# A change to a kernel

A Trainium2 kernel in Tile for eight cores. Each change is traced through the code before it is run; then its result is given, and at the end why.

## The inputs

From the reference program:

~~~python
kernel_name = 'mk_seq_preln_d2_jaxref_r8_fc35a2'
~~~

The reference program's inputs, by name, type and shape, before any split over the cores:

~~~text
L0_attn_x: bfloat16 [16, 256, 256]
L0_attn_wq: bfloat16 [256, 256]
L0_attn_wk: bfloat16 [256, 256]
L0_attn_wv: bfloat16 [256, 256]
L0_attn_wo: bfloat16 [256, 256]
L0_ffn_w_gate_up: bfloat16 [2048, 256]
L0_ffn_w_down: bfloat16 [256, 1024]
L1_attn_Wq: bfloat16 [256, 256]
L1_attn_bq: bfloat16 [256]
L1_attn_Wk: bfloat16 [256, 64]
L1_attn_bk: bfloat16 [64]
L1_attn_Wv: bfloat16 [256, 64]
L1_attn_bv: bfloat16 [64]
L1_attn_Wo: bfloat16 [64, 256]
L1_attn_bo: bfloat16 [256]
L1_ffn_Wg: bfloat16 [8, 256]
L1_ffn_W1: bfloat16 [8, 176, 256]
L1_ffn_W2: bfloat16 [8, 176, 256]
L1_ffn_W3: bfloat16 [8, 256, 176]
~~~

## The kernel

This version passes the check below.

~~~python
from contextlib import nullcontext
import numpy as np
import ml_dtypes
from concourse import bass, mybir
F32 = mybir.dt.float32
BF16 = mybir.dt.bfloat16
ALU = mybir.AluOpType
ACTF = mybir.ActivationFunctionType
AX = mybir.AxisListType
LAG = 1
LO, HI = 1e-30, 1e30
WARM = 13
FILL = (12, 0, 0)
KEEP = 0
SPLIT = 6
ACCB = ((2, 5), ())
HEAD = 3
TANH = set()
KDT = F32
def input_shard_spec():
    return {"L0_attn_x": (("core_a", "core_b", "hbm"), None, None)}
def _consts():
    ident = np.eye(128)
    r = np.arange(128)
    dup = ((r[:, None] // 32 == r[None, :] // 32) & (r[:, None] % 16 == r[None, :] % 16)).astype(np.float64)
    inv = 1.0 / 10000.0 ** (np.arange(8) * 2.0 / 16)
    ang = np.arange(256)[None, :] * inv[r % 8][:, None]
    rr = (r % 32)[:, None]
    cs = np.where(rr < 16, np.cos(ang), np.where(rr < 24, -np.sin(ang), np.sin(ang)))
    mneg = np.where(r[None, :] <= r[:, None], 0.0, -30000.0)
    c1 = np.concatenate([ident, dup, cs, mneg], axis=1)
    sel8 = np.zeros((8, 128))
    for i in range(128):
        sel8[i // 16, i] = 0.5
    ones = np.ones((8, 256))
    c2 = np.concatenate([sel8, ones], axis=1)
    return c1.astype(ml_dtypes.bfloat16), c2.astype(ml_dtypes.bfloat16)
def kernel(tc, ins, outs):
    nc = tc.nc
    out = outs[0]
    c1_np, c2_np = _consts()
    c1_d = nc.inline_tensor(c1_np, name="kc1")
    c2_d = nc.inline_tensor(c2_np, name="kc2")
    V, S, G, T = nc.vector, nc.scalar, nc.gpsimd, nc.tensor
    with tc.sbuf_pool(name="w", bufs=1) as wp, tc.sbuf_pool(name="a", bufs=5) as ap, \
            tc.sbuf_pool(name="h", bufs=2) as hp, \
            tc.psum_pool(name="pa", bufs=2) as pa_, tc.psum_pool(name="pc", bufs=1) as pc:
        kept = {}
        def keep_(shape, dt, name):
            if name not in kept:
                kept[name] = wp.tile(shape, dt, name=name)
            return kept[name]
        def wt_(s, shape, dt=F32):
            return pc.tile(shape, dt, name=f"w{s}")
        def st_(s, shape, dt=F32):
            return pa_.tile(shape, dt, name=f"s{s}")
        def acc_(s, shape):
            return pc.tile(shape, F32, name=f"acc{s}")
        xin = [keep_([128, 2, 256], BF16, name=f"xin{s}") for s in range(2)]
        def load(name, shape, src, eng):
            t = keep_(shape, BF16, name=name)
            eng.dma_start(out=t[:], in_=src)
            return t
        def load_w(key, cols, eng):
            return load("w_" + key, [128, 2, cols], ins[key].rearrange("(k p) c -> p k c", p=128), eng)
        xsrc = lambda s: ins["L0_attn_x"][s].rearrange("(t p) d -> p t d", p=128)
        nc.sync.dma_start(out=xin[0][:], in_=xsrc(0))
        wq = load_w("L0_attn_wq", 256, nc.scalar)
        nc.sync.dma_start(out=xin[1][:], in_=xsrc(1))
        wk = load_w("L0_attn_wk", 256, nc.scalar)
        wv = load_w("L0_attn_wv", 256, nc.sync)
        c1 = load("c1", [128, 640], c1_d[:, :], nc.scalar)
        wo = load_w("L0_attn_wo", 256, nc.sync)
        ident = c1[:, 0:128]
        dup = c1[:, 128:256]
        cs = c1[:, 256:512]
        mneg = c1[:, 512:640]
        wz = keep_([128, 512], BF16, name="wz")
        V.memset(wz[:], 0.0)
        wd = keep_([128, 1], F32, name="wd")
        S.activation(out=wd[:], in_=wz[:, 0:1], func=ACTF.Exp)
        pz = acc_(1, [128, 512])
        for _ in range(WARM):
            T.matmul(pz[:], wz[:, 0:128], wz[:], start=True, stop=True)
        nhalf = keep_([128, 2], F32, name="nhalf")
        G.memset(nhalf[:], -0.5)
        vaug = []
        for s in range(2):
            a = keep_([128, 2, 16, 17], BF16, name=f"va0_{s}")
            G.memset(a[:, :, :, 16:17], 1.0)
            b = keep_([128, 2, 4, 17], BF16, name=f"va1_{s}")
            G.memset(b[:, :, :, 16:17], 1.0)
            vaug.append((a, b))
        ones = keep_([128, 128], BF16, name="ones")
        G.memset(ones[:], 1.0)
        nms = []
        for s in range(2):
            nms.append([])
            for i in range(2):
                t = keep_([128, 2, 128], BF16, name=f"nm{s}{i}")
                G.memset(t[:], 0.0)
                nms[s].append(t)
        def pad_l0(w, name):
            t = keep_([128, 2, 4, 128], BF16, name=name)
            tv = t[:].rearrange("p k g (j r) -> p (k g j) r", r=32)
            nv = w[:].rearrange("p k (h i) -> p (k h) i", i=16)
            V.tensor_copy(out=tv[:, :, 0:16], in_=nv)
            V.tensor_copy(out=tv[:, :, 16:24], in_=nv[:, :, 8:16])
            V.tensor_copy(out=tv[:, :, 24:32], in_=nv[:, :, 0:8])
            return t
        W = {}
        def prep0():
            W["q0"] = pad_l0(wq, "wqp")
            W["k0"] = pad_l0(wk, "wkp")
        def prep_ffn():
            W["guT"] = keep_([128, 2, 2048], BF16, name="wguT")
            nc.sync.dma_start_transpose(out=W["guT"][:], in_=ins["L0_ffn_w_gate_up"][:, :])
            W["dT"] = keep_([128, 8, 256], BF16, name="wdT")
            nc.sync.dma_start_transpose(out=W["dT"][:], in_=ins["L0_ffn_w_down"][:, :])
        def prep_l1_loads():
            W["l1q"] = load_w("L1_attn_Wq", 256, nc.sync)
            W["l1k"] = load_w("L1_attn_Wk", 64, nc.sync)
            W["l1v"] = load_w("L1_attn_Wv", 64, nc.sync)
            W["l1o"] = load("l1o", [64, 256], ins["L1_attn_Wo"][:, :], nc.sync)
            bias = keep_([1, 640], BF16, name="bias")
            for key, lo, n in (("bq", 0, 256), ("bk", 256, 64), ("bo", 384, 256)):
                nc.sync.dma_start(out=bias[0:1, lo:lo + n], in_=ins["L1_attn_" + key][None, :])
            W["bias"] = bias
            W["bvc"] = load("bvc", [64, 1], ins["L1_attn_bv"][:, None], nc.sync)
            W["wg8"] = load("wg8", [8, 256], ins["L1_ffn_Wg"][:, :], nc.sync)
        def prep_w3_loads():
            w3n = keep_([128, 2, 8, 176], BF16, name="w3n")
            for k in range(2):
                nc.sync.dma_start(out=w3n[:, k], in_=ins["L1_ffn_W3"][:, k * 128:(k + 1) * 128, :].rearrange("e d h -> d e h"))
            W["w3n"] = w3n
        def prep_moe_loads():
            for i in (1, 2):
                W[f"w{i}T"] = keep_([128, 2, 1408], BF16, name=f"w{i}T")
                nc.sync.dma_start_transpose(out=W[f"w{i}T"][:], in_=ins[f"L1_ffn_W{i}"].rearrange("e h d -> (e h) d"))
        def prep_w3():
            w3p = keep_([128, 2, 11, 8, 16], BF16, name="w3p")
            W["w3T"] = keep_([128, 11, 256], BF16, name="w3T")
            for k in range(2):
                for e in range(0, 8, 2):
                    cp = G.tensor_copy if (k, e) < (1, 4) else V.tensor_copy
                    if (k, e) == (1, 4):
                        while ("rope", 0, 2) not in W:
                            yield 0.3
                    with tc.issue_after(W["rope", 0, 2].ins) if (k, e) >= (1, 4) else nullcontext():
                      cp(out=w3p[:, k, :, e:e + 2].rearrange("p c e q -> p e c q"),
                         in_=W["w3n"][:, k, e:e + 2].rearrange("p e (q c) -> p e c q", q=16))
                nc.sync.dma_start_transpose(out=W["w3T"][:, :, k * 128:(k + 1) * 128], in_=w3p[:, k].rearrange("p c e q -> p (c e q)"))
        def prep_moe():
            yield 0
            W["wgT"] = keep_([128, 2, 8], BF16, name="wgT")
            pg = wt_(1, [128, 2, 256], BF16)
            for k in range(2):
                T.transpose(pg[:, k, 0:8], W["wg8"][:, k * 128:(k + 1) * 128], ident[0:8, 0:8])
            V.tensor_copy(out=W["wgT"][:], in_=pg[:, :, 0:8])
            pw = wt_(1, [128, 8])
            for k in range(2):
                T.matmul(pw[:], ones[:], W["wgT"][:, k, :], start=(k == 0), stop=(k == 1))
            W["wsum"] = keep_([128, 8], F32, name="wsum")
            V.tensor_copy(out=W["wsum"][:], in_=pw[:])
        def make_idf():
            W["idf"] = keep_([128, 128], F32, name="idf")
            with tc.issue_after(W["pow"].ins):
                G.tensor_copy(out=W["idf"][:], in_=ident)
        def pad_l1(src, dst, f=1.0):
            sv = src.rearrange("p h (i a) -> p h a i", a=2)
            d0 = dst[:, :, 0:16].rearrange("p h (a i) -> p h a i", a=2)
            for o, i in ((d0, sv), (dst[:, :, 16:24], sv[:, :, 1, :]), (dst[:, :, 24:32], sv[:, :, 0, :])):
                if f == 1.0:
                    G.tensor_copy(out=o, in_=i)
                else:
                    G.tensor_scalar_mul(o, i, f)
        def gsum(src, n, P, name):
            v = src.rearrange("p h (g d) -> p h g d", g=4)
            a = keep_([P, n, 16], F32, name=name + "a")
            b = keep_([P, n, 16], F32, name=name + "b")
            G.tensor_add(out=a[:], in0=v[:, :, 0, :], in1=v[:, :, 1, :])
            G.tensor_add(out=b[:], in0=v[:, :, 2, :], in1=v[:, :, 3, :])
            G.tensor_add(out=a[:], in0=a[:], in1=b[:])
            return a
        def prep_l1():
            l1qs = gsum(W["l1q"][:].rearrange("p k (h c) -> p (k h) c", c=64), 8, 128, "l1qs")
            W["q1"] = keep_([128, 2, 128], BF16, name="l1qp")
            pad_l1(l1qs[:], W["q1"][:].rearrange("p k (h r) -> p (k h) r", r=32), 0.25)
            yield 1
            W["k1"] = keep_([128, 2, 128], BF16, name="l1kp")
            pad_l1(W["l1k"][:].rearrange("p k (h c) -> p (k h) c", c=16), W["k1"][:].rearrange("p k (h r) -> p (k h) r", r=32))
            yield 1
            bias = W["bias"]
            bqs = gsum(bias[0:1, 0:256].rearrange("p (h c) -> p h c", c=64), 4, 1, "bqs")
            W["bq"] = keep_([1, 128], BF16, name="bqp")
            pad_l1(bqs[:], W["bq"][:].rearrange("p (h r) -> p h r", r=32), 0.25)
            yield 1
            W["bk"] = keep_([1, 128], BF16, name="bkp")
            pad_l1(bias[0:1, 256:320].rearrange("p (h c) -> p h c", c=16), W["bk"][:].rearrange("p (h r) -> p h r", r=32))
            bvr = keep_([64, 128], BF16, name="bvr")
            G.tensor_copy(out=bvr[:], in_=W["bvc"][:].to_broadcast([64, 128]))
            yield 1
            one = W["c2"][0:1, 128:384]
            pb = wt_(1, [128, 2])
            T.matmul(pb[:, 0:1], W["bq"][0:1, :], one[:, 0:1], start=True, stop=True)
            T.matmul(pb[:, 1:2], W["bk"][0:1, :], one[:, 0:1], start=True, stop=True)
            W["bcol"] = keep_([128, 2], F32, name="bcol")
            V.tensor_copy(out=W["bcol"][:], in_=pb[:])
            pcv = wt_(1, [128, 256])
            T.matmul(pcv[:], bvr[:], W["l1o"][:], start=True, stop=False)
            T.matmul(pcv[:], one[:, 0:128], bias[0:1, 384:640], start=False, stop=True)
            W["cvec"] = keep_([128, 256], F32, name="cvec")
            V.tensor_copy(out=W["cvec"][:], in_=pcv[:])
        wo_mm, order = {}, {}
        def fill(s, n, after):
            if n:
                pz = acc_(s, [128, 512])
                with tc.issue_after(after.ins):
                    for _ in range(n):
                        T.matmul(pz[:, 0:256], wz[:, 0:128], wz[:, 0:256], start=True, stop=True)
        def resid_stats(s, res, parts, x, stats):
            lst = [ap.tile([128, 6], F32, name=f"lnst{t}") for t in range(2)]
            lve = ap.tile([128, 2], F32, name="lnve")
            lmv = ap.tile([128, 2, 2], F32, name="lnmv")
            lrs = ap.tile([128, 2], F32, name="lnrs")
            for t in range(2):
                if parts is not None:
                    V.tensor_add(out=res[:, t, :], in0=parts[t], in1=x[:, t, :])
                with tc.issue_after(order[0].ins) if s == 1 and 0 in order and parts is not None else nullcontext():
                    V.bn_stats(out=lst[t][:], in_=res[:, t, :])
            if parts is None:
                lv = [ap.tile([128, 1], F32, name=f"lnv{t}") for t in range(2)]
                lm = [ap.tile([128, 2], F32, name=f"lnm{t}") for t in range(2)]
                lr = [ap.tile([128, 1], F32, name=f"lnr{t}") for t in range(2)]
                for t in range(2):
                    V.bn_aggr(out=lm[t][:], in_=lst[t][:])
                    V.tensor_scalar_add(lv[t][:], lm[t][:, 1:2], 1e-5)
                    W["pow"] = G.tensor_tensor(out=lr[t][:], in0=lv[t][:], in1=nhalf[:, 0:1], op=ALU.pow)
                stats[:] = list(zip(lm, lr))
                return
            for t in range(2):
                V.bn_aggr(out=lmv[:, t, :], in_=lst[t][:])
            order[s] = V.tensor_scalar_add(lve[:], lmv[:, :, 1], 1e-5)
            W["pow"] = G.tensor_tensor(out=lrs[:], in0=lve[:], in1=nhalf[:], op=ALU.pow)
            stats[:] = [(lmv[:, t, :], lrs[:, t:t + 1]) for t in range(2)]
        def transp(s, src, name):
            ps = wt_(s, [128, 2, 256], BF16)
            for t in range(2):
                for k in range(2):
                    T.transpose(ps[:, k, t * 128:(t + 1) * 128], src[:, t, k * 128:(k + 1) * 128], ident)
            dst = ap.tile([128, 2, 256], BF16, name=name, bufs=2)
            acts[s] = S.copy(out=dst[:], in_=ps[:])
            return dst
        def layernorm_T(s, x, st, xnT=None):
            xn = ap.tile([128, 2, 256], BF16, name="xn")
            ps = wt_(s, [128, 2, 256], BF16)
            xnT = ap.tile([128, 2, 256], BF16, name="xnT") if xnT is None else xnT
            for t in range(2):
                mv, rs = st[t]
                order[s] = V.tensor_scalar(xn[:, t, :], x[:, t, :], mv[:, 0:1], rs[:, 0:1], ALU.subtract, ALU.mult)
                for k in range(2):
                    T.transpose(ps[:, k, t * 128:(t + 1) * 128], xn[:, t, k * 128:(k + 1) * 128], ident)
                S.copy(out=xnT[:, :, t * 128:(t + 1) * 128], in_=ps[:, :, t * 128:(t + 1) * 128])
            return xnT
        BLK = ((0, 0, 0), (128, 128, 0), (256, 128, 128))
        acts, count = {}, {}
        def preload(func, key=None):
            if key is not None:
                count[key] = count.get(key, 0) + 1
                if count[key] % 2:
                    return
            d = ap.tile([128, 1], F32, name="wd2")
            with tc.issue_after(acts[0].ins), tc.issue_after(acts[1].ins):
                S.activation(out=d[:], in_=wz[:, 0:1], func=func)
        def heads1(s, st, va, at):
            qk, kd, _ = st
            po = acc_(s, [128, 2, 4, 17])
            ps, pt = {}, {}
            def score(h):
                r0 = h * 32
                p = ps[h] = st_(s, [128, 384])
                for _ in range(KEEP):
                    T.matmul(p[:], wz[:, 0:128], wz[:, 0:384], start=True, stop=True)
                for lo, n, q0 in ((0, 128, 0), (128, 256, 128)):
                    T.matmul(p[:, lo:lo + n], qk[r0:r0 + 32, 0, q0:q0 + 128], kd[r0:r0 + 32, 0:n],
                             start=(lo == 0), stop=False, skip_group_check=True)
                for lo in (0, 256):
                    T.matmul(p[:, lo:lo + 128], ident, mneg, start=False, stop=True, skip_group_check=True)
            def soft(h):
                p = ps[h]
                nm = [ap.tile([128, 1], F32, name=f"nm{s}{t}") for t in range(2)]
                e = pt[h] = ap.tile([128, 384], BF16, name=f"pt{s}")
                for t, lo, n in ((0, 0, 128), (1, 128, 256)):
                    V.tensor_reduce(out=nm[t][:], in_=p[:, lo:lo + n], axis=AX.X, op=ALU.max, negate=True)
                for t, lo, n in ((0, 0, 128), (1, 128, 256)):
                    acts[s] = S.activation(out=e[:, lo:lo + n], in_=p[:, lo:lo + n], func=ACTF.Exp, bias=nm[t][:])
            def value(h):
                pp = wt_(s, [128, 384], BF16)
                for lo in (0, 128, 256):
                    T.transpose(pp[:, lo:lo + 128], pt[h][:, lo:lo + 128], ident)
                e = ap.tile([128, 384], BF16, name=f"ptT{s}")
                if h in (1, 3):
                    V.tensor_copy(out=e[:], in_=pp[:])
                else:
                    acts[s] = S.copy(out=e[:], in_=pp[:])
                T.matmul(po[:, 0, h, :], e[:, 0:128], va[:, 0, h, :], start=True, stop=True)
                T.matmul(po[:, 1, h, :], e[:, 128:256], va[:, 0, h, :], start=True, stop=False)
                T.matmul(po[:, 1, h, :], e[:, 256:384], va[:, 1, h, :], start=False, stop=True)
            score(0)
            yield 0.5
            score(1)
            for h in range(4):
                soft(h)
                yield 0.5
                if h + 2 < 4:
                    score(h + 2)
                value(h)
                yield 0.5
            if s == 1:
                preload(ACTF.Silu)
            rec = ap.tile([128, 2, 4], F32, name="rec1")
            V.reciprocal(rec[:], po[:, :, :, 16])
            V.tensor_mul(out=at[:, :, 0:64].rearrange("p t (h c) -> p t h c", c=16), in0=po[:, :, :, 0:16],
                         in1=rec[:, :, :, None].to_broadcast([128, 2, 4, 16]))
        def attention(x, s, l1, res, ln, use_max=True):
            nh = 4 if l1 else 16
            ng = nh // 4
            va = vaug[s][1 if l1 else 0]
            xnT = layernorm_T(s, x, ln)
            if l1:
                xb = ap.tile([128, 2, 256], F32, name="xb", bufs=2)
                with tc.issue_after(W["pow"].ins):
                    for t in range(2):
                        G.tensor_add(out=xb[:, t, :], in0=x[:, t, :], in1=W["cvec"][:])
            yield 4
            st = {}
            def front_a(g):
                pqk = wt_(s, [128, 2, 256])
                for i, w in enumerate((W["q1"], W["k1"]) if l1 else (W["q0"], W["k0"])):
                    for k in range(2):
                        lw = w[:, k, :] if l1 else w[:, k, g, :]
                        T.matmul(pqk[:, i, :], lw, xnT[:, k, :], start=(k == 0), stop=(k == 1))
                qk = ap.tile([128, 2, 256], BF16, name=f"qk{s}")
                if l1:
                    for i in (1, 0):
                        V.scalar_tensor_tensor(qk[:, i, :], pqk[:, i, :], W["bcol"][:, i:i + 1], cs, ALU.add, ALU.mult)
                else:
                    W["rope", s, g] = V.tensor_mul(out=qk[:], in0=pqk[:], in1=cs[:, None, :].to_broadcast([128, 2, 256]))
                st[g] = [qk, None, None]
            def front_b(g):
                pkd = wt_(s, [128, 256], KDT)
                T.matmul(pkd[:], dup, st[g][0][:, 1, :], start=True, stop=True)
                kd = ap.tile([128, 256], BF16, name=f"kd{s}")
                V.tensor_copy(out=kd[:], in_=pkd[:])
                st[g][1] = kd
            def rowmax(g):
                qk, kd, _ = st[g]
                nm = nms[s][g % 2]
                for j in range(4):
                    r0 = j * 32
                    pm = st_(s, [128, 384])
                    for lo, q0, k0 in BLK:
                        T.matmul(pm[:, lo:lo + 128], qk[r0:r0 + 32, 0, q0:q0 + 128], kd[r0:r0 + 32, k0:k0 + 128],
                                 start=(lo == 0), stop=(lo == 128), skip_group_check=True)
                    for lo in (0, 256):
                        T.matmul(pm[:, lo:lo + 128], ident, mneg, start=False, stop=True, skip_group_check=True)
                    V.tensor_reduce(out=nm[:, 0, r0:r0 + 1], in_=pm[:, 0:128], axis=AX.X, op=ALU.max, negate=True)
                    V.tensor_reduce(out=nm[:, 1, r0:r0 + 1], in_=pm[:, 128:384], axis=AX.X, op=ALU.max, negate=True)
                    yield 0.6
                pnm = wt_(s, [128, 256], BF16)
                for t in range(2):
                    T.transpose(pnm[:, t * 128:(t + 1) * 128], nm[:, t, :], ident)
                nmT = ap.tile([128, 256], BF16, name=f"nmT{s}")
                V.tensor_copy(out=nmT[:], in_=pnm[:])
                st[g][2] = nmT
            at = ap.tile([128, 2, 256], BF16, name="at", bufs=2)
            def scores(g, j):
                qk, kd, nmT = st[g]
                ps = []
                for jj in (j, j + 1):
                    ps.append(st_(s, [128, 384]))
                for lo, n, kc in ((0, 256, 0), (256, 128, 1)):
                    q0 = 256 - n
                    for i in range(2):
                        r0 = (j + i) * 32
                        T.matmul(ps[i][:, lo:lo + n], kd[r0:r0 + 32, kc * 128:(kc + 1) * 128], qk[r0:r0 + 32, 0, q0:256],
                                 start=(lo == 0), stop=not use_max, skip_group_check=True)
                    if use_max:
                        for i in range(2):
                            r0 = (j + i) * 32
                            T.matmul(ps[i][:, lo:lo + n], ones[r0:r0 + 32, :], nmT[r0:r0 + 32, q0:256], start=False, stop=True, skip_group_check=True)
                pts = []
                for i in range(2):
                    pt = ap.tile([128, 384], BF16, name=f"pt{s}")
                    acts[s] = S.activation(out=pt[:], in_=ps[i][:], func=ACTF.Exp, scale=0.25)
                    dv = pt[:].rearrange("p (c q) -> p c q", q=128)[:, 0:3:2, :]
                    G.affine_select(out=dv, in_=dv, pattern=[[0, 2], [1, 128]], compare_op=ALU.is_ge, fill=0.0, base=0, channel_multiplier=-1)
                    pts.append(pt)
                st[g, j] = pts
            def values(g, j):
                for i in range(2):
                    h = g * 4 + j + i
                    pt = st[g, j][i]
                    if h % 8 == 0:
                        st["po"] = acc_(s, [128, 2, 8, 17])
                    po = st["po"]
                    T.matmul(po[:, 0, h % 8, :], pt[:, 0:128], va[:, 0, h, :], start=True, stop=True)
                    T.matmul(po[:, 1, h % 8, :], pt[:, 128:256], va[:, 0, h, :], start=True, stop=False)
                    T.matmul(po[:, 1, h % 8, :], pt[:, 256:384], va[:, 1, h, :], start=False, stop=True)
                if h % 8 == 7 or h == nh - 1:
                    norm(h // 8)
            def norm(hb):
                n = min(8, nh)
                po = st["po"]
                rec = recs[s][:, hb] if not l1 else ap.tile([128, 2, 8], F32, name="rec")
                V.reciprocal(rec[:, :, 0:n], po[:, :, 0:n, 16])
                V.tensor_mul(out=at[:, :, hb * 128:hb * 128 + n * 16].rearrange("p t (h c) -> p t h c", c=16), in0=po[:, :, 0:n, 0:16],
                             in1=rec[:, :, 0:n, None].to_broadcast([128, 2, n, 16]))
            front_a(0)
            yield 1
            front_b(0)
            pv = (st_ if l1 else wt_)(s, [128, 2, 256])
            for t in range(2):
                o = pv[:, t, 0:nh * 16]
                for k in range(2):
                    T.matmul(o, xnT[:, k, t * 128:(t + 1) * 128], (W["l1v"] if l1 else wv)[:, k, :], start=(k == 0), stop=(k == 1))
            S.copy(out=va[:, :, :, 0:16], in_=pv[:, :, 0:nh * 16].rearrange("p t (h c) -> p t h c", c=16))
            yield 1
            if l1:
                yield from heads1(s, st[0], va, at)
            prev = None
            for g in range(0 if l1 else ng):
                if use_max:
                    yield from rowmax(g)
                for j in (0, 2):
                    scores(g, j)
                    yield 0.5
                    if g + 1 < ng:
                        (front_a if j == 0 else front_b)(g + 1)
                        yield 0.5
                    if prev is not None:
                        values(*prev)
                        yield 0.5
                    prev = (g, j)
            if not l1:
                values(*prev)
            pw = None
            if not l1:
                aT = transp(s, at, "aT")
                pw = wt_(s, [128, 2, 256])
                for t in range(2):
                    for k in range(2):
                        mm = T.matmul(pw[:, t, :], aT[:, k, t * 128:(t + 1) * 128], wo[:, k, :], start=(k == 0), stop=(k == 1))
            else:
                pa = wt_(s, [64, 256], BF16)
                for t in range(2):
                    T.transpose(pa[:, t * 128:(t + 1) * 128], at[:, t, 0:64], ident)
                aT = ap.tile([64, 256], BF16, name="aT1")
                V.tensor_copy(out=aT[:], in_=pa[:])
                pw = wt_(s, [128, 2, 256])
                for t in range(2):
                    mm = T.matmul(pw[:, t, :], aT[:, t * 128:(t + 1) * 128], W["l1o"][:], start=True, stop=True)
                x = xb
            resid_stats(s, res, [pw[:, t, :] for t in range(2)], x, ln)
            wo_mm[s] = mm
            if not l1:
                preload(ACTF.Silu, "a0")
            yield 3
        def up(s, c, lg, lu, xnT, name):
            pb = (acc_ if name == "hm" and c in ACCB[s] else wt_ if c % 3 == 2 and (name == "hh" or c >= 8) else st_)(s, [128, 2, 256])
            for i, lw in enumerate((lg, lu)):
                for k in range(2):
                    T.matmul(pb[:, i, :], lw(k), xnT[:, k, :], start=(k == 0), stop=(k == 1))
            a = ap.tile([128, 256], F32, name="sg")
            h = (hp.tile([128, 256], BF16, name=f"hm{c}") if name == "hm" else hh[s][c] if c < HEAD else ap.tile([128, 256], BF16, name=name))
            if (s, name) in TANH:
                th = ap.tile([128, 256], F32, name="th")
                S.activation(out=th[:], in_=pb[:, 0, :], func=ACTF.Tanh, scale=0.5)
                V.scalar_tensor_tensor(a[:], th[:], 1.0, pb[:, 0, :], ALU.add, ALU.mult)
                V.scalar_tensor_tensor(h[:], a[:], 0.5, pb[:, 1, :], ALU.mult, ALU.mult)
            else:
                acts[s] = S.activation(out=a[:], in_=pb[:, 0, :], func=ACTF.Silu)
                W[name, s] = V.tensor_mul(out=h[:], in0=pb[:, 1, :], in1=a[:])
            return h
        def down(acc, h, w, first, last):
            for t in range(2):
                r = T.matmul(acc[:, t * 256:(t + 1) * 256], h[:, t * 128:(t + 1) * 128], w, start=(first and t == 0), stop=last, skip_group_check=True)
            return r
        def ffn_chunk(s, c):
            return up(s, c, lambda k: W["guT"][:, k, c * 128:(c + 1) * 128], lambda k: W["guT"][:, k, 1024 + c * 128:1024 + (c + 1) * 128], xnf[s], "hh")
        def ffn_head(x, s, ln, use_max):
            layernorm_T(s, x, ln, xnf[s])
            if s == 1 and not use_max:
                fill(s, FILL[0], wo_mm[s])
            yield 4
            for c in range(HEAD):
                hs[s].append(ffn_chunk(s, c))
                yield 1
        def ffn_tail(x, s, res, ln, prep):
            acc = acc_(s, [128, 512])
            for c in range(HEAD, 8):
                hs[s].append(ffn_chunk(s, c))
                yield 1
                if c - HEAD < 4:
                    with tc.issue_after(W["hh", s].ins), (tc.issue_after(W["pow"].ins) if W["pow"] else nullcontext()):
                        next(prep, None)
                for n in range(max(0, c - 3) if c > HEAD else 0, c - 2):
                    down(acc, hs[s][n], W["dT"][:, n, :], n == 0, False)
            for c in range(5, 8):
                mm = down(acc, hs[s][c], W["dT"][:, c, :], False, c == 7)
            resid_stats(s, res, [acc[:, t * 256:(t + 1) * 256] for t in range(2)], x, ln)
            if s == 1:
                fill(s, FILL[2], mm)
            with tc.issue_after(W["hh", s].ins), tc.issue_after(W["pow"].ins), tc.issue_after(mm.ins):
                for _ in prep:
                    pass
            yield 3 if s == 1 else 0.5
        def moe(x, s, res, st):
            xh = ap.tile([128, 2, 256], BF16, name="xh", bufs=2)
            xl = ap.tile([128, 2, 256], BF16, name="xl", bufs=2)
            xnT = layernorm_T(s, x, st)
            pxT = st_(s, [128, 2, 256])
            for t in range(2):
                c = slice(t * 128, (t + 1) * 128)
                for k in range(2):
                    T.transpose(pxT[:, k, c], x[:, t, k * 128:(k + 1) * 128], W["idf"][:])
                S.copy(out=xh[:, :, c], in_=pxT[:, :, c])
                with tc.issue_after(order[s].ins):
                    V.tensor_sub(out=xl[:, :, c], in0=pxT[:, :, c], in1=xh[:, :, c])
            if s == 1:
                fill(s, FILL[1], wo_mm[s])
            yield 4
            gate = {}
            def gating():
                pgs = acc_(s, [128, 2, 8])
                for t in range(2):
                    for n, (src, k) in enumerate(((xh, 0), (xh, 1), (xl, 0), (xl, 1))):
                        T.matmul(pgs[:, t, :], src[:, k, t * 128:(t + 1) * 128], W["wgT"][:, k, :], start=(n == 0), stop=(n == 3))
                sc = ap.tile([128, 2, 8], F32, name="sc")
                m8 = ap.tile([128, 2, 8], F32, name="m8")
                e8 = ap.tile([128, 2, 8], F32, name="e8")
                ge = ap.tile([128, 2, 8], F32, name="ge")
                for t in range(2):
                    mv, rs = st[t]
                    V.scalar_tensor_tensor(sc[:, t, :], W["wsum"][:], mv[:, 0:1], pgs[:, t, :], ALU.mult, ALU.subtract)
                    V.tensor_scalar(sc[:, t, :], sc[:, t, :], rs[:, 0:1], -1.0, ALU.mult, ALU.mult)
                yield None
                for t in range(2):
                    V.max(out=m8[:, t, :], in_=sc[:, t, :])
                mh = ap.tile([128, 2, 1], F32, name="mh")
                V.tensor_add(out=mh[:], in0=m8[:, :, 0:1], in1=m8[:, :, 1:2])
                V.tensor_tensor(out=ge[:], in0=sc[:], in1=m8[:, :, 1:2].to_broadcast([128, 2, 8]), op=ALU.is_ge)
                for t in range(2):
                    V.scalar_tensor_tensor(e8[:, t, :], mh[:, t, :].to_broadcast([128, 8]), -0.5, sc[:, t, :], ALU.mult, ALU.add)
                S.activation(out=e8[:], in_=e8[:], func=ACTF.Tanh)
                yield 1
                wt = ap.tile([128, 2, 8], BF16, name="wt")
                V.scalar_tensor_tensor(wt[:], e8[:], 1.0, ge[:], ALU.add, ALU.mult)
                pwt = wt_(s, [8, 256], BF16)
                for t in range(2):
                    T.transpose(pwt[:, t * 128:(t + 1) * 128], wt[:, t, :], ident)
                wT = ap.tile([8, 256], BF16, name="wT")
                V.tensor_copy(out=wT[:], in_=pwt[:])
                pwb = wt_(s, [128, 256])
                T.matmul(pwb[:], W["c2"][:, 0:128], wT[:], start=True, stop=True)
                wb = ap.tile([128, 256], BF16, name="wb")
                S.copy(out=wb[:], in_=pwb[:])
                gate["wb"] = wb
            hs = []
            w1v = [W[n][:].rearrange("p k (m c) -> p k c m", c=11) for n in ("w1T", "w2T")]
            gt_ = gating()
            next(gt_)
            acc = []
            def downs(n, h2, ts):
                if not acc:
                    a = acc_(s, [128, 512])
                    b = acc_(0, [128, 512]) if s == 1 else None
                    acc.extend((a[:, 0:256], b[:, 0:256] if b is not None else a[:, 256:512]))
                for t in ts:
                    T.matmul(acc[t], h2, W["w3T"][:, n, :], start=(n == 0 and (t == 0 or s == 1)), stop=(n == 10), skip_group_check=True)
            done, full = 0, (11 if s == 0 else SPLIT)
            for c in range(full):
                hs.append(up(s, c, lambda k: w1v[0][:, k, c], lambda k: w1v[1][:, k, c], xnT, "hm"))
                yield 1
                for _ in range(2):
                    if next(gt_, None) is not None:
                        yield 0.5
                if c == full - 1:
                    for _ in gt_:
                        yield 0.5
                if "wb" in gate and c >= max(ACCB[s], default=0):
                    while (done <= c - 2 or c == full - 1) and done < full:
                        h2 = ap.tile([128, 256], BF16, name="h2")
                        (V if done % 2 == 1 or done in (0, 10) else G).tensor_mul(out=h2[:], in0=hs[done][:], in1=gate["wb"][:])
                        for t in range(2):
                            downs(done, h2[:, t * 128:(t + 1) * 128], (t,))
                        done += 1
                        yield 0.3
            for t in range(2):
                q, hq = slice(t * 128, (t + 1) * 128), []
                for c in range(full, 11):
                    pb = (wt_ if c % 3 == 2 else st_)(s, [128, 2, 128])
                    for i in range(2):
                        for k in range(2):
                            T.matmul(pb[:, i, :], w1v[i][:, k, c], xnT[:, k, q], start=(k == 0), stop=(k == 1))
                    a = ap.tile([128, 128], F32, name="sgq")
                    S.activation(out=a[:], in_=pb[:, 0, :], func=ACTF.Silu)
                    h = ap.tile([128, 128], BF16, name="hq")
                    V.tensor_mul(out=h[:], in0=pb[:, 1, :], in1=a[:])
                    h2 = ap.tile([128, 128], BF16, name="h2q")
                    V.tensor_mul(out=h2[:], in0=h[:], in1=gate["wb"][:, q])
                    hq.append(h2)
                    if c >= full + 2:
                        downs(c - 2, hq[c - 2 - full][:], (t,))
                for c in (9, 10) if full < 11 else ():
                    downs(c, hq[c - full][:], (t,))
                V.tensor_add(out=res[:, t, :], in0=acc[t], in1=x[:, t, :])
                if s == 1:
                    send(1 + t, every[1][t], res[:, t, :])
            if s == 0:
                send(0, every[0], res[:].rearrange("p t d -> p (t d)"))
            yield 2
        recs = [keep_([128, 2, 2, 8], F32, name=f"recs{s}") for s in range(2)]
        xnf = [keep_([128, 2, 256], BF16, name=f"xnf{s}") for s in range(2)]
        hh = [[keep_([128, 256], BF16, name=f"hh{s}{c}") for c in range(HEAD)] for s in range(2)]
        hs = [[], []]
        def layer0(s, use_max):
            ln = []
            hs[s].clear()
            resid_stats(s, xs[s][0], None, None, ln)
            if s == 0 and not use_max:
                prep0()
            yield from attention(xs[s][0], s, False, xs[s][1], ln, use_max)
            if s == 1 and not use_max:
                W["safe"] = count_safe()
            yield from ffn_head(xs[s][1], s, ln, use_max)
        def tail0(s):
            yield from ffn_tail(xs[s][1], s, xs[s][2], lns[s], (prep_l1, prep_moe)[s]())
        def layer1(s):
            yield from attention(xs[s][2], s, True, xs[s][3], lns[s])
            for cost in moe(xs[s][3], s, mine[s], lns[s]):
                yield cost * (0.1 if s == 0 else 1.0)
        def tail(s):
            yield from tail0(s)
            if s == 1:
                preload(ACTF.Exp)
            yield from layer1(s)
        lns = [[], []]
        def count_safe():
            ok = []
            for s in range(2):
                r = recs[s][:].rearrange("p b t h -> p (b t h)")
                ge = ap.tile([128, 32], F32, name="okge")
                V.tensor_scalar(ge[:], r, LO, None, ALU.is_ge)
                o = ap.tile([128, 32], BF16, name="ok")
                V.scalar_tensor_tensor(o[:], r, HI, ge[:], ALU.is_le, ALU.mult)
                ok.append(o)
            pk = st_(1, [1, 64])
            for s in range(2):
                T.matmul(pk[:, s * 32:s * 32 + 32], ones[:, 0:1], ok[s][:], start=True, stop=True)
            tot = keep_([1, 1], F32, name="oktot")
            V.tensor_reduce(out=tot[:], in_=pk[:], axis=AX.X, op=ALU.add)
            n = keep_([1, 1], mybir.dt.int32, name="okn")
            V.tensor_copy(out=n[:], in_=tot[:])
            return n
        def prep_chain():
            W["c2"] = load("c2", [8, 384], c2_d[:, :], nc.sync)
            prep_w3_loads()
            yield 0
            make_idf()
            with tc.issue_after(W["pow"].ins):
                yield from prep_w3()
            prep_ffn()
            prep_l1_loads()
            prep_moe_loads()
        mine = [keep_([128, 2, 256], BF16, name=f"mine{s}") for s in range(2)]
        every = [keep_([128, 8, 512], BF16, name="every0"), [keep_([128, 8, 256], BF16, name=f"every1{t}") for t in range(2)]]
        xs = [[xin[s]] + [keep_([128, 2, 256], F32, name=f"x{i}_{s}") for i in (1, 2, 3)] for s in range(2)]
        groups = [list(range(8))]
        def advance(live, until):
            while live:
                e = min(live, key=lambda e: e[0])
                try:
                    e[0] += next(e[1])
                except StopIteration:
                    live.remove(e)
                    if e[2] == until:
                        return
        ov = out[:, :, :].rearrange("(r s) (t p) d -> s p r t d", s=2, p=128)
        cc = None
        def send(i, dst, src):
            cc.remote_dma_broadcast_einops(dst[:], src, remote_sem=cc.sems[i], repeat="R p f -> S p R f")
            cc.wait_inc(cc.sems[i], 16, acquire=[dst[:]])
            if i == 0:
                for r in range(0, 8, 2):
                    nc.sync.dma_start(out=ov[0, :, r], in_=dst[:, r, :].rearrange("p (t d) -> p t d", t=2))
                    nc.sync.dma_start(out=ov[0, :, r + 1], in_=dst[:, r + 1, :].rearrange("p (t d) -> p t d", t=2))
            else:
                for r in range(0, 8, 2):
                    eng = nc.sync if r % 4 == 0 else nc.scalar
                    eng.dma_start(out=ov[1, :, r:r + 2, i - 1], in_=dst[:, r:r + 2, :])
        live = [[0.0, layer0(0, False), 0], [LAG, layer0(1, False), 1], [7.0, prep_chain(), 2]]
        advance(live, -1)
        safe = nc.values_load(W["safe"][0:1, 0:1], min_val=0, max_val=8192)
        last = (dict(acts), dict(W), dict(wo_mm), [list(h) for h in hs], [list(l) for l in lns])
        def rest():
            W["pow"] = None
            order.clear()
            advance([[0.0, tail(0), 0], [LAG, tail(1), 1]], -1)
        gt = keep_([128, 2], BF16, name="gt")
        with tc.issue_after(W["pow"].ins):
            gate_ins = G.tensor_copy(out=gt[:], in_=W["w3T"][:, 10, 127:129])
        tc.hold_ready_signals(groups, gate_ins.ins)
        with tc.collective(replica_groups=groups, shared_outs=[every[0][:], every[1][0][:], every[1][1][:]], sems=3) as cc:
            with tc.If(safe >= 8192, preferred_fallthrough_block=True) as cmp:
                rest()
            with cmp.Else():
                for d, k in zip((acts, W, wo_mm), last):
                    d.clear()
                    d.update(k)
                order.clear()
                for i in range(2):
                    lns[i].clear()
                advance([[0.0, layer0(0, True), 0], [LAG, layer0(1, True), 1]], -1)
                rest()
~~~

## The check

Each version is built for the chip and then run in the instruction-level simulator with its race detector on. The run must end, and the outputs must be finite and agree with the reference within bounds. A version can fail by a data race, a semaphore race, a deadlock, NaN or inf, wrong values, a read of memory that it has not written, or a refusal by the build. The simulator fills memory that was never written with NaN and refuses most reads of bytes that still belong to an earlier tile. Tile gives a tile its slot at its first write; tiles of one tag take their slots in the order in which the code first writes them, while other ready work may be reordered; a deadlock over slots is found when the kernel is built.

## Change 1, to the kernel above

~~~diff
--- before.py
+++ after.py
@@ -639,7 +639,7 @@
         def layer1(s):
             yield from attention(xs[s][2], s, True, xs[s][3], lns[s])
             for cost in moe(xs[s][3], s, mine[s], lns[s]):
-                yield cost * (0.1 if s == 0 else 1.0)
+                yield cost * (1.0 if s == 0 else 1.0)
         def tail(s):
             yield from tail0(s)
             if s == 1:
~~~

### Trace

1. The diff has one hunk, in `layer1`: `yield cost * (0.1 if s == 0 else 1.0)` becomes `yield cost * (1.0 if s == 0 else 1.0)`. No tile, shape, semaphore or index changes. The number reaches `advance`, where `e = min(live, key=lambda e: e[0])` picks the stream whose code is emitted next. So the order in which stream 0's and stream 1's `moe` are written changes, and with it the first-write order of tags they share, such as `h2` and `sg`.

2. Clock up to `moe`, from `advance([[0.0, tail(0), 0], [LAG, tail(1), 1]], -1)` with LAG 1.
Stream 0: `ffn_tail` has five `yield 1` (0 to 5), then 0.5 gives 5.5. Attention adds 4, 1, 1 (11.5), `heads1` adds 0.5 and eight times 0.5 (16), then `yield 3`: `moe` begins at 19.
Stream 1: 1 to 6, `yield 3` gives 9, attention reaches 15, `heads1` 19.5, `yield 3`: `moe` begins at 22.5.

3. Old multiplier: stream 0's `moe` costs, up to its last block, 4 + 11 + 0.5 + 11 × 0.3 = 18.8, scaled to 1.88. It reaches its end at 20.88, before 22.5. So stream 0 was emitted whole before stream 1's `moe` started. That no longer holds.

4. New emission of stream 0 (`full` = 11, ACCB[0] = (2, 5)): 19 + 4 = 23 for gating and up 0; gating's second part at 24; its third part and up 1 at 24.5; up 2 at 25.5; up 3 at 26.5; up 4 at 27.5; up 5 at 28.5. At 29.5, c = 5 meets `c >= max(ACCB[s], default=0)`, and `done <= c - 2` emits h2 number 0 at 29.5, 1 at 29.8, 2 at 30.1, 3 at 30.4. Then number 4 at 31.7, 5 at 33.0, 6 at 34.3, 7 at 35.6, 8 to 10 at 36.9, 37.2, 37.5. The closing `V.tensor_add(out=res[:, t, :], in0=acc[t], ...)` comes at 37.8.

5. New emission of stream 1 (`full` = SPLIT = 6, default 0): gating and up 0 at 26.5, second part at 27.5, third part and up 1 at 28, up 2 at 29. At 30, c = 2 admits done = 0. Then h2 number 1 at 31.3, 2 at 32.6, and at c = 5 numbers 3, 4, 5 at 33.9, 34.2, 34.5. The split part follows at 34.8.

6. Do the streams meet on `acc0`? Stream 0's `a = acc_(s, [128, 512])` is first written at 29.5. Stream 1's `b = acc_(0, [128, 512]) if s == 1 else None` is first written at 30. `acc_` draws from `pc`, `bufs=1`. So `b` must await release of stream 0's accumulator, whose last reader is the add emitted at 37.8. Is that alone fatal? No: other ready work may be reordered ahead of a blocked matmul, so stream 0 could still finish if it needs nothing held by stream 1.

7. Does stream 0 need something stream 1 holds? Both use `h2 = ap.tile([128, 256], BF16, name="h2")`, one tag with no stream suffix, in `ap` with `bufs=5`. Order: s0 #0, #1, s1 #0, s0 #2, #3, s1 #1, s0 #4, s1 #2, s0 #5, s1 #3, s1 #4, s0 #6, s1 #5, s0 #7 to #10. Each stream 1 h2 is read by two matmuls; `downs(done, h2[...], (t,))` with t = 1 writes `acc[1]`, which is `b`. While `b` has no slot, that read cannot run and the h2 tile cannot be released.

8. Slots: stream 0's #0 to #5 go into its own accumulator and are freed. Stream 1's #0 to #4 each keep one; after #4 all five are held. Stream 0's #6 comes next and needs a slot. A slot frees only after a matmul into `b`; `b` frees only after stream 0's add; the add follows stream 0's matmul with n == 10, which needs h2 #6 through #10. The cycle is closed. Tag order forbids #6 from overtaking stream 1's #4.

9. Remaining places, briefly: `hm{c}` in `hp` has two slots and each stream takes one per c < 6, so it blocks nothing. `w`, `s` and `pt` names carry the stream. `send` uses a separate `cc.sems[i]` per transfer, so order there gives no shared count.

10. Forecast: the certain fault is a slot cycle between `acc0` (one slot) and `h2` (five slots), by first-write order and independent of engine timing. The build should find this deadlock before any simulation of values, in the `If` branch that calls `rest()`.

Verdict before the run: it deadlocks (chance of passing: 4 in 100).

### Result

The version deadlocked.

~~~text
concourse.bass_interp.DeadlockException: Deadlock detected!
Tile acc0_1559 (needed by I-1561, InstMatmult from kernel.py::580) is waiting for a slot of tag 'acc0' (without tag= or offset=, a tile's tag is its name) of pool 'pc' (bufs=1); all of that tag's slots are held by acc0_1549.
Tile h2_1648 (needed by I-1649, InstTensorTensor from kernel.py::594) is waiting for a slot of tag 'h2' (without tag= or offset=, a tile's tag is its name) of pool 'a' (bufs=5); all of that tag's slots are held by h2_1556, h2_1588, h2_1614, h2_1640, h2_1644.
Tile h2q_1741 (needed by I-1742, InstTensorTensor from kernel.py::611) is waiting for a slot of tag 'h2q' (without tag= or offset=, a tile's tag is its name) of pool 'a' (bufs=5); all of that tag's slots are held by h2q_1674, h2q_1685, h2q_1696, h2q_1708, h2q_1720.
If the tiles on a line above must be live at the same time, raise bufs= for their tag or give some of them another tag.
Core 0, ins I-1591, InstMatmult from kernel.py::580 deadlocked waiting for instruction I-1561, InstMatmult from kernel.py::580 to start in instruction I-1591
Core 0, ins I-1617, InstMatmult from kernel.py::580 deadlocked waiting for instruction I-1591, InstMatmult from kernel.py::580 to start in instruction I-1617
Core 0, ins I-1650, InstMatmult from kernel.py::580 deadlocked waiting for instruction I-1649, InstTensorTensor from kernel.py::594 to complete in instruction I-1650
Core 0, ins I-1651, InstMatmult from kernel.py::580 deadlocked waiting for instruction I-1649, InstTensorTensor from kernel.py::594 to complete in instruction I-1651
Core 0, ins I-1653, InstTensorTensor from kernel.py::594 deadlocked waiting for instruction I-1649, InstTensorTensor from kernel.py::594 to start in instruction I-1653
Core 0, ins I-1655, InstMatmult from kernel.py::580 deadlocked waiting for instruction I-1653,
~~~

## Trying a fix

Steps 6 to 8 found this. acc0_1559 is stream 1's `b` behind acc0_1549; h2_1648 is stream 0's number 6, behind five stream 1 tiles. h2q_1741 follows from them. Stream 0 needs `h2` slots that no tile awaiting `b` can hold, so each stream gets its own tag.

~~~diff
--- before.py
+++ after.py
@@ -591,5 +591,5 @@
                 if "wb" in gate and c >= max(ACCB[s], default=0):
                     while (done <= c - 2 or c == full - 1) and done < full:
-                        h2 = ap.tile([128, 256], BF16, name="h2")
+                        h2 = ap.tile([128, 256], BF16, name=f"h2{s}")
                         (V if done % 2 == 1 or done in (0, 10) else G).tensor_mul(out=h2[:], in0=hs[done][:], in1=gate["wb"][:])
                         for t in range(2):
~~~

With tags `h20` and `h21`, stream 0 reaches its closing add using only its own tiles; that releases `acc0`, then `b`, stream 1's `h21` and its `h2q`. The new tag adds 5 × 512 = 2560 bytes per partition, and the printed tiles appear to leave roughly 9 KB. The other risk is that `send(1, ...)` and `send(2, ...)` are now written before `send(0, ...)`; their separate semaphores and buffers make that look harmless. Chance of passing: 86 in 100.

The patched version passed the check.

The run confirms that a tag per stream removes the deadlock and that the extra 2560 bytes fit; it does not test the 9 KB estimate, and the patched version was not run on a chip. The patch cures the fault, keeps the interleaving and gives up only that space. "using only its own tiles" is false: stream 0 still draws on the shared tag `sg`, whose readers never wait for `b`. Raising `h2` to `bufs=7` should also do.

## Why change 1 failed

The deciding rule is the one stated with the check: tiles of one tag are first written in code order, so a blocked tile cannot be overtaken by a later one of its tag, although other ready work can pass it. Before the change, the factor `0.1` had `advance` write the whole of stream 0's `moe` first. All its `h2` tiles therefore came ahead of any that wait for `b`.

On a chip. The build stops while the instructions are being ordered, so no program exists and nothing reaches a chip.

The trace in hindsight. Steps 6 to 8 decided it, and they hold. Recounted, the clocks 29.5, 30, 34.2 and 34.3 hold, as does the old end at 20.88 before 22.5. The message does not name the stream of each tile, but numbering on from the first accumulator in the order of steps 4 and 5 gives the pairing that the trace predicted. The trace did not foresee the `h2q` wait, which is a consequence: those five tiles feed stream 1's own accumulator, whose products wait behind stream 1's `h2` number 5. It named no second fault, and the patched version showed none. That version keeps the interleaving and the order on `acc0`, and passes with only `h2` parted, so the wait for `acc0` alone is not fatal, as step 6 says.

To carry over. When a change alters the yield costs that interleave two emitters, recompute the first-write order of every tag they share. Check whether one stream's waiting tiles can fill a pool tag that the holder of the awaited slot still needs.
